# A change to a kernel

A Trainium2 kernel in raw Bass. Each change is traced through the code before it is run; then its result is given, and at the end why.

## The inputs

From the reference program:

~~~python
kernel_name = 'mk_gnn_ffn_d1_gnn_r8_1b421a'
~~~

The reference program's inputs, by name, type and shape:

~~~text
x: float32 [6250, 256]
src: int32 [100000]
dst: int32 [100000]
edge_weight: float32 [100000]
edge_weight_n2: float32 [100000]
L0_gnn_gamma: float32 [256]
L0_gnn_beta: float32 [256]
L0_gnn_W_in: float32 [256, 256]
L0_gnn_b_in: float32 [256]
L0_gnn_W_out: float32 [256, 256]
L0_gnn_b_out: float32 [256]
L0_gnn_W_x2i: float32 [512, 512]
L0_gnn_b_x2i: float32 [512]
L0_gnn_W_h2h: float32 [256, 512]
L0_ffn_router_w1: float32 [256, 128]
L0_ffn_router_b1: float32 [128]
L0_ffn_router_w2: float32 [128, 6]
L0_ffn_router_b2: float32 [6]
L0_ffn_expert_w1: float32 [6, 256, 256]
L0_ffn_expert_b1: float32 [6, 256]
L0_ffn_expert_w2: float32 [6, 256, 256]
L0_ffn_expert_b2: float32 [6, 256]
L0_ffn_expert_w3: float32 [6, 256, 256]
L0_ffn_expert_b3: float32 [6, 256]
~~~

## The kernel

This version passes the check below. Parts that the changes do not touch are left out, as marked.

~~~python
from contextlib import ExitStack
import concourse.bass as bass
from concourse import mybir
P = 128
N = 6250
E = 100000
D = 256
H = D // P
EPS = 1e-5
NT = -(-N // P)
NP = NT * P
TAIL = N - (NT - 1) * P
BLK = 7
# ... lines 14 to 24 left out
GN = 448
ST = 4
GP = GN // ST
GROUPS = -(-N // GN)
NE = 6
ROWX = D + 2
REG = 6400
STEPS = 2 * GROUPS * GN // P + NE
# ... lines 33 to 39 left out
def reached(eng, sem, value):
    if not isinstance(value, int) or value > 0:
        eng.wait_ge(sem, value)
# ... lines 43 to 48 left out
def tile_at(x, i):
    return x[:, i, :] if isinstance(i, int) else x[:, bass.ds(i, 1), :].rearrange("p a d -> p (a d)")
def persistent(nc, ctx):
    def sb(name, shape, dt=F32):
        return ctx.enter_context(nc.sbuf_tensor(name, shape, dt))
    return {
        "ident": sb("ident", [P, P]),
        "eps": sb("eps", [P, 1]),
        "wx": sb("wx", [P, 2 * H, 2 * D]),
        "wh": sb("wh", [P, H, 2 * D]),
# ... lines 59 to 72 left out
        "accT": sb("accT", [P, H, ACCW]),
        "we": sb("we", [P, 3, NE, H, D]),
        "far": sb("far", [1, 1], I32),
        "prior": sb("prior", [P, NE, NE]),
    }
def for_edges(nc, ctx):
    def sb(name, shape, dt=F32):
        return ctx.enter_context(nc.sbuf_tensor(name, shape, dt))
# ... lines 81 to 89 left out
def normalise_nodes(nc, c, bank, a, dram, z_out):
    with ExitStack() as ctx:
        def sb(name, shape, dt=F32):
            return ctx.enter_context(nc.sbuf_tensor(name, shape, dt))
        def sem(name):
            return nc.alloc_semaphore("n_" + name)
        X = c["accT"][:].rearrange("p h n -> p (h n)")[:, 0:NT * D].rearrange("p (t d) -> p t d", d=D)
        XN = sb("XN", [P, BLK, D])
# ... lines 98 to 164 left out
        def _(sp):
# ... lines 166 to 172 left out
            for name, src in (
                ("gamma", a["L0_gnn_gamma"].rearrange("(k p) -> p k", p=P)),
                ("beta", a["L0_gnn_beta"].rearrange("(k p) -> p k", p=P)),
                ("wx", a["L0_gnn_W_x2i"].rearrange("(k p) n -> p k n", p=P)),
                ("wh", a["L0_gnn_W_h2h"].rearrange("(k p) n -> p k n", p=P)),
# ... lines 178 to 223 left out
        def _(act):
# ... lines 225 to 233 left out
            def transposed(t, j):
                act.wait_ge(xT_s, t + 1)
                nc.scalar.copy(c["xlT"][:, :, bass.ds(t * P, P)],
# ... lines 237 to 263 left out
        def _(pe):
            pe.wait_ge(consts, 2)
            def edges():
                pe.wait_ge(wn_s, 2)
                for ch in range(EC):
                    if ch >= 2:
                        pe.wait_ge(edge_c, ch - 1)
                    for k, v in enumerate((srcf, rel, iwn, own)):
                        last = nc.tensor.transpose(bank[ch % 2][:, k * P:(k + 1) * P], v[:, ch, :], c["ident"][:])
                    last.then_inc(edge_T, 1)
                for ch in range(EC):
                    last = nc.tensor.transpose(bank[2 + ch // 4][0:1, (ch % 4) * P:(ch % 4 + 1) * P], least[:, ch:ch + 1], c["ident"][:])
                last.then_inc(base_T, 1)
# ... lines 277 to 279 left out
            def block_turn(i, q):
                for j in range(BLK):
                    pe.wait_ge(xn_s, BLK * i + j + 1)
                    reached(pe, xTc_s, BLK * i + j - 3)
                    for h in range(H):
                        mm = nc.tensor.transpose(bank[4 + j % 4][:, h * P:(h + 1) * P], XN[:, j, h * P:(h + 1) * P], c["ident"][:])
                    mm.then_inc(xT_s, 1)
            block_turns(pe, block_turn, edges)
        @block.vector
        def _(dve):
            nc.vector.memset(X[:, NT - 1, :], 0.0).then_inc(tail_z, 1)
            def edges():
# ... lines 292 to 297 left out
                nc.vector.tensor_tensor(rel, dstf, least[:].unsqueeze(2).to_broadcast([P, EC, P]), ALU.subtract).then_inc(rel_s, 1)
# ... lines 299 to 302 left out
                nc.vector.tensor_tensor(iwn, wrow[:, 0], near, ALU.mult).then_inc(wn_s, 1)
                nc.vector.tensor_tensor(own, wrow[:, 1], near, ALU.mult).then_inc(wn_s, 1)
                dve.wait_ge(wn_s, 2)
                nc.vector.tensor_tensor(iwf, wrow[:, 0], iwn, ALU.subtract).then_inc(wf_s, 1)
                nc.vector.tensor_tensor(owf, wrow[:, 1], own, ALU.subtract).then_inc(wf_s, 1)
            def feature_stats(i):
                dve.wait_ge(xTc_s, BLK * i + BLK)
                half = BLK * P // 2
                for h in range(H):
                    for k in range(2):
                        width = half if not isinstance(i, int) or i < NB - 1 or k == 0 else N - (2 * NB - 1) * half
                        nc.vector.bn_stats(fstat[:, h, bass.ds(2 * i + k, 1), :].rearrange("p a s -> p (a s)"),
                                           c["xlT"][:, h, bass.ds((2 * i + k) * half, width)]).then_inc(fst, 1)
            def block_turn(i, q):
# ... lines 317 to 325 left out
                for j in range(BLK):
                    mm = nc.vector.bn_aggr(mv[:, j, :], stats[:, j, :])
                mm.then_inc(mv_s, 1)
# ... lines 329 to 332 left out
                nc.vector.scalar_tensor_tensor(out=nmr[:], in0=mv[:, :, 0], scalar=-1.0, in1=rstd[:],
                                               op0=ALU.mult, op1=ALU.mult).then_inc(rs_s, 1)
# ... lines 335 to 349 left out
            nc.vector.tensor_tensor(c["scale"][:], frs[:], c["gamma"][:], ALU.mult).then_inc(fsc, 1)
            dve.wait_ge(fsc, 1)
            nc.vector.tensor_tensor(fms[:], fmv[:, :, 0], c["scale"][:], ALU.mult).then_inc(fms_s, 1)
            dve.wait_ge(fms_s, 1)
            nc.vector.tensor_tensor(c["shift"][:], c["beta"][:], fms[:], ALU.subtract).then_inc(fsc, 1)
def transform_nodes(nc, c, bank, a, dram, z_out):
    with ExitStack() as ctx:
        def sb(name, shape, dt=F32):
            return ctx.enter_context(nc.sbuf_tensor(name, shape, dt))
        def sem(name):
            return ctx.enter_context(nc.semaphore(name))
        hT = sb("hT", [P, BLK, H, P])
# ... lines 362 to 372 left out
        def _(pool):
            nc.gpsimd.memset(c["accT"][:].rearrange("p h n -> p (h n)"), 0.0).then_inc(acc_z, 1)
            pool.wait_ge(acc_z, 1)
            pool.wait_ge(z_out, 16 * 4)
        def node_turns(eng, step):
            def body(i, first, last):
# ... lines 379 to 382 left out
        def _(act):
            def step(i, j, t, first):
                reached(act, mm_s, t - BLK + 1)
                for h in range(H):
                    mm = nc.scalar.activation(hT[:, j, h, :], c["xlT"][:, h, bass.ds(t * P, P)], ACT.Identity,
                                              bias=c["shift"][:, h:h + 1], scale=c["scale"][:, h:h + 1])
                mm.then_inc(h_s, 1)
            node_turns(act, step)
        @block.tensor
        def _(pe):
            def step(i, j, t, first):
                pe.wait_ge(h_s, t + 1)
                reached(pe, f_s, t - BLK + 1)
                for h in range(H):
                    mm = nc.tensor.matmul(bank[j][:], hT[:, j, h, :], c["wio"][:, h, :], start=(h == 0), stop=(h == H - 1))
                mm.then_inc(mm_s, 1)
            node_turns(pe, step)
        @block.vector
        def _(dve):
            dve.wait_ge(b_in, 32)
            def step(i, j, t, first):
# ... lines 404 to 407 left out
                nc.vector.tensor_tensor(F[:, j, :], bank[j][:], bio[:], ALU.add).then_inc(f_s, 1)
            node_turns(dve, step)
        @block.sync
        def _(sp):
            for k, name in enumerate(("L0_gnn_b_in", "L0_gnn_b_out")):
                sp.dma_start(bio[:, k * D:(k + 1) * D], a[name].rearrange("(a d) -> a d", a=1).partition_broadcast(P)).then_inc(b_in, 16)
            def step(i, j, t, first):
                sp.wait_ge(f_s, t + 1)
                sp.dma_start(dram["Fin"][bass.ds(t * P, P), :], F[:, j, 0:D]).then_inc(out_in[j], 16)
                sp.dma_start(dram["Fout"][bass.ds(t * P, P), :], F[:, j, D:2 * D]).then_inc(out_out[j], 16)
# ... lines 418 to 421 left out
def sum_over_edges(nc, c, bank, a, dram):
    with ExitStack() as ctx:
        def sb(name, shape, dt=F32):
            return ctx.enter_context(nc.sbuf_tensor(name, shape, dt))
        def sem(name):
            return ctx.enter_context(nc.semaphore(name))
# ... lines 428 to 432 left out
        G = sb("G", [P, BODY, D])
# ... lines 434 to 458 left out
        def edge_turns(eng, quad_step, tile_step):
            def body(i, first, last):
                for q in range(2):
                    quad_step(i, q, 2 * i + q, first and q == 0, last and q == 1)
                    for u in range(QUAD):
                        tile_step(i, q, u, BODY * i + QUAD * q + u, first, last)
            turns(eng, TURNS, body, peel_last=True)
        @block.sync
        def _(sp):
            def tile_step(i, q, u, t, first, last):
                reached(sp, o_s, t - QUAD + 1)
                base = sp.value_load(c["base"][0:1, bass.ds(t, 1)], min_val=0, max_val=N - 1)
                sp.dma_start(W[:, u, :], dram["Fout"][bass.ds(base, P), :]).then_inc(w_in[u], 16)
            def turn(i, first, last):
                for j in range(BODY):
                    tile_step(i, j // QUAD, j % QUAD, BODY * i + j, first, last)
            turn(0, True, False)
            for n in range(3):
                start = 1 + NE * n
                with sp.Fori(start, start + NE) as i:
                    turn(i, False, False)
                    sp.dma_start(c["we"][:, n, bass.ds(i - start, 1)].rearrange("p a k d -> p (a k) d"),
                                 a[f"L0_ffn_expert_w{n + 1}"][bass.ds(i - start, 1)].rearrange("a (k p) d -> p (a k) d", p=P)
# ... lines 482 to 487 left out
        def _(pool):
            def gather(j):
                pool.indirect_dma_start(G[:, j, :], None, dram["Fin"],
                                        bass.IndirectOffsetOnAxis(ap=gsrc[:, j // QUAD, j % QUAD:j % QUAD + 1], axis=0)
                                        ).then_inc(g_in[j], 16)
            def scatter(j, t):
# ... lines 494 to 496 left out
                pool.indirect_dma_start(dram[f"T{j % 2}"],
                                        bass.IndirectOffsetOnAxis(ap=sdst[:, j // QUAD, j % QUAD:j % QUAD + 1], axis=0),
                                        O[:, j, :], None, compute_op=ALU.add).then_inc(t_out[j % 2], 16)
            def quad_step(i, q, Q, first, last):
                if not last:
# ... lines 502 to 504 left out
            def tile_step(i, q, u, t, first, last):
                if not (last and q == 1):
# ... lines 507 to 521 left out
        def _(act):
            def stage_quad(Q, q):
                nc.scalar.copy(stage[:, q], c["col"][:, bass.ds(QUAD * Q, QUAD), :])
                nc.scalar.copy(gsrc[:, q], c["col"][:, bass.ds(QUAD * Q, QUAD), 0:1].rearrange("p t a -> p (t a)")).then_inc(stage_s, 1)
            def quad_step(i, q, Q, first, last):
                if last:
# ... lines 528 to 539 left out
            def tile_step(i, q, u, t, first, last):
# ... lines 541 to 549 left out
        def _(pe):
# ... lines 551 to 556 left out
            def quad_step(i, q, Q, first, last):
                if not last:
# ... lines 559 to 564 left out
            def tile_step(i, q, u, t, first, last):
# ... lines 566 to 569 left out
                for h in range(H):
                    mm = nc.tensor.matmul(bank[2 + j % 2][:, h * P:(h + 1) * P], G[:, j, h * P:(h + 1) * P],
                                          place_w[:, j % 2, :], start=True, stop=True)
                mm.then_inc(a_s, 1)
# ... lines 574 to 582 left out
        def _(dve):
            def quad_step(i, q, Q, first, last):
                dve.wait_ge(stage_s, Q + 1)
            def add_sums(j, t):
                dve.wait_ge(a_s, t + 1)
                reached(dve, add_s, t)
                base = dve.value_load(c["base"][0:1, bass.ds(t, 1)], min_val=0, max_val=N - 1)
                at = c["accT"][:, :, bass.ds(base, P)]
                nc.vector.tensor_tensor(at, bank[2 + j % 2][:, 0:D].rearrange("p (h n) -> p h n", h=H), at, ALU.add).then_inc(add_s, 1)
            def tile_step(i, q, u, t, first, last):
# ... lines 593 to 595 left out
                nc.vector.tensor_scalar(place_w[:, j % 2, :], c["iota"][:], s[:, 1:2], s[:, 2:3], ALU.is_equal, ALU.mult)
# ... lines 597 to 600 left out
                nc.vector.tensor_scalar(same[:, j % 2, :], srcs, s[:, 0:1], s[:, 3:4], ALU.is_equal, ALU.mult)
                nc.vector.scalar_tensor_tensor(out=cnt_junk[:, j % 2, :], in0=srcs, scalar=s[:, 0:1], in1=c["below"][:],
                                               op0=ALU.is_equal, op1=ALU.mult, accum_out=seen[:, q, u:u + 1]).then_inc(same_s, 1)
                if not (first and j == 0):
                    add_sums((j - 1) % BODY, t - 1)
                if u == QUAD - 1:
# ... lines 607 to 610 left out
                    nc.vector.scalar_tensor_tensor(out=moved[:, q], in0=seen[:, q], scalar=1.0, in1=c["spare"][:],
                                                   op0=ALU.min, op1=ALU.mult).then_inc(cl_s, 1)
# ... lines 613 to 617 left out
def sum_far_edges(nc, c, bank, dram):
    with ExitStack() as ctx:
        def sb(name, shape, dt=F32):
            return ctx.enter_context(nc.sbuf_tensor(name, shape, dt))
        def sem(name):
            return ctx.enter_context(nc.semaphore(name))
# ... lines 624 to 626 left out
        G = sb("far_G", [P, 2, D])
# ... lines 628 to 649 left out
        def if_far(eng, body, fold, before=lambda: None):
# ... lines 651 to 662 left out
        def _(sp):
            def tile_step(t, first):
                reached(sp, t_out[0], 16 * t)
                reached(sp, t_out[1], 16 * t)
                sp.dma_start(edge[:].unsqueeze(2), dram["slow"][:, bass.ds(t * P, P)].rearrange("k (p a) -> p k a", a=1)).then_inc(e_in, 16)
            def fold(t):
# ... lines 669 to 672 left out
                sp.dma_start(G[:, 0, :], dram["TA"][bass.ds(t * P, P), :]).then_inc(f_in, 16)
            if_far(sp, tile_step, fold)
        @block.vector
        def _(dve):
            def tile_step(t, first):
# ... lines 678 to 680 left out
                for k in range(2):
                    row = bank[k][:, 0:P]
                    nc.vector.tensor_scalar(same[:, k, :], row, edge[:, 1 - k:2 - k], edge[:, 2 + k:3 + k], ALU.is_equal, ALU.mult)
                    nc.vector.scalar_tensor_tensor(out=junk[:], in0=row, scalar=edge[:, 1 - k:2 - k], in1=c["below"][:],
                                                   op0=ALU.is_equal, op1=ALU.mult, accum_out=seen[:, k:k + 1]).then_inc(same_s, 1)
                    dve.wait_ge(same_s, 2 * t + 1 + k)
                nc.vector.scalar_tensor_tensor(out=moved[:], in0=seen[:], scalar=1.0, in1=c["spare"][:, 0:2],
                                               op0=ALU.min, op1=ALU.mult).then_inc(moved_s, 1)
# ... lines 689 to 691 left out
            def fold(t):
                dve.wait_ge(fT_s, t + 1)
                at = c["accT"][:, :, bass.ds(t * P, P)]
                nc.vector.tensor_tensor(at, bank[4][:, 0:D].rearrange("p (h n) -> p h n", h=H), at, ALU.add).then_inc(fa_s, 1)
            if_far(dve, tile_step, fold)
        @block.gpsimd
        def _(pool):
            def tile_step(t, first):
                pool.wait_ge(gidx_s, t + 1)
                pool.sem_inc(held, 1)
                for k, table in enumerate(("Fin", "Fout")):
                    pool.indirect_dma_start(G[:, k, :], None, dram[table],
                                            bass.IndirectOffsetOnAxis(ap=gidx[:, k:k + 1], axis=0)).then_inc(g_in[k], 16)
# ... lines 705 to 707 left out
                for k, table in enumerate(("TA", "T0")):
                    pool.indirect_dma_start(dram[table], bass.IndirectOffsetOnAxis(ap=sidx[:, k:k + 1], axis=0),
                                            O[:, k, :], None, compute_op=ALU.add).then_inc(t_out[k], 16)
                for k in range(2):
                    pool.wait_ge(t_out[k], 16 * t + 16)
            def clear():
                nc.gpsimd.memset(O[:], 0.0).then_inc(z_s, 1)
                pool.wait_ge(z_s, 1)
                for n in range(0, ROWS, 2 * P):
                    pool.dma_start(dram["TA"][n:n + 2 * P].rearrange("(p r) d -> p (r d)", p=P),
                                   O[:].rearrange("p r d -> p (r d)")).then_inc(z_out, 16)
                pool.wait_ge(z_out, 16 * ROWS // (2 * P))
                pool.sem_inc(z_s, 1)
            if_far(pool, tile_step, lambda t: pool.wait_ge(fa_s, t + 1), clear)
        @block.tensor
        def _(pe):
            def tile_step(t, first):
                pe.wait_ge(e_in, 16 * t + 16)
                for k in range(2):
                    nc.tensor.transpose(bank[k][:, 0:P], edge[:, 1 - k:2 - k].to_broadcast([P, P]), c["ident"][:]).then_inc(bc_s, 1)
                pe.wait_ge(same_s, 2 * t + 2)
                for k in range(2):
                    pe.wait_ge(g_in[k], 16 * t + 16)
                    nc.tensor.matmul(bank[2 + k][:, 0:D], same[:, k, :], G[:, k, :], start=True, stop=True).then_inc(mm_s, 1)
            def fold(t):
                pe.wait_ge(f_in, 16 * t + 16)
                reached(pe, fa_s, t)
                for h in range(H):
                    mm = nc.tensor.transpose(bank[4][:, h * P:(h + 1) * P], G[:, 0, h * P:(h + 1) * P], c["ident"][:])
                mm.then_inc(fT_s, 1)
            if_far(pe, tile_step, fold)
        @block.scalar
        def _(act):
            def tile_step(t, first):
                for k in range(2):
                    act.wait_ge(mm_s, 2 * t + 1 + k)
                    nc.scalar.copy(O[:, k, :], bank[2 + k][:, 0:D]).then_inc(o_s, 1)
            if_far(act, tile_step, lambda t: act.wait_ge(fa_s, t + 1), lambda: act.wait_ge(z_s, 2))
def start_of(g):
    return min(GN * g, N - GN) if isinstance(g, int) else GN * g
def group_turns(eng, turn):
    turn(0, 0)
    with eng.Fori(0, (GROUPS - 4) // 2) as i:
        turn(2 * i + 1, 1)
        turn(2 * i + 2, 0)
    for g in range(GROUPS - 3, GROUPS + 1):
        turn(g, g % 2)
def has(g, n):
    return not isinstance(g, int) or 0 <= g + n < GROUPS
def gate_nodes(nc, c, bank, a, dram):
    with ExitStack() as ctx:
        def sb(name, shape, dt=F32):
            return ctx.enter_context(nc.sbuf_tensor(name, shape, dt))
        def sem(name):
            return ctx.enter_context(nc.semaphore(name))
        T3 = [GP, ST, NE]
        T4 = [GP, ST, NE, NE]
        xg = sb("xg", [GP, 2, ST, D])
        tg = sb("tg", [GP, 2, ST, D])
        aT = sb("aT", [P, 2, H, GN])
        hT = sb("hTg", [P, 2, H, GN])
        gate = sb("gate", [P, H, GN])
        new = sb("new", [P, H, GN])
        yT = sb("yT", [P, H, GN])
        rhT = sb("rhT", [P, GN])
        pay = sb("pay", [GP, 2, ST, ROWX])
        stats = sb("lstats", [GP, ST, 6])
        mv = sb("lmv", [GP, ST, 2])
        sd = sb("lsd", [GP, ST])
        rstd = sb("lrstd", [GP, ST])
        lg = sb("lg", T3)
        lg2 = sb("lg2", T3)
        pexp = sb("pexp", T3)
        pr = sb("pr", T3)
        m1 = sb("m1", [GP, ST])
        s1 = sb("s1", [GP, ST])
        r1 = sb("r1", [GP, ST])
        m2 = sb("m2", [GP, ST])
        s2 = sb("s2", [GP, ST])
        r2 = sb("r2", [GP, ST])
        pd = sb("pd", T3)
        pex = sb("pex", T3)
        pse = sb("pse", T3)
        gt = sb("gt", T4)
        eq = sb("eq", T4)
        rank = sb("rank", T3)
        sel = sb("sel", T3, BF16)
        one = sb("one", [GP, 2, ST, NE])
        tmp = sb("tmp", [GP, 2, ST, NE])
        tmp2 = sb("tmp2", [GP, 2, ST, NE])
        slot = sb("slot", T3)
        slotf = sb("slotf", [GP, 2, ST])
        sloti = sb("sloti", [GP, 2, ST], I32)
        wsum = sb("wsum", [GP, 2, ST])
        tri = sb("tri", [GP, GP], BF16)
        ones = sb("ones", [GP, P], BF16)
        node = sb("node", [GP, ST])
        fresh = sb("fresh", [GP, ST])
        held = sem("held4")
        k_s = sem("k_s")
        k2_s = sem("k2_s")
        x_in = [sem(f"gx_in{q}") for q in range(2)]
        t_in = sem("gt_in")
        ts_s = sem("ts_s")
        tT_s = sem("tT_s")
        ao_s = sem("ao_s")
        h_s = sem("gh_s")
# ... lines 815 to 820 stand in the diff
        x1_out = [sem(f"x1_out{q}") for q in range(2)]
        mv_s = sem("lmv_s")
        sd_s = sem("lsd_s")
        y_s = sem("y_s")
        y2_s = sem("y2_s")
        yT_s = sem("yT_s")
        yTc_s = sem("yTc_s")
        r_s = sem("r_s")
        rh_s = sem("rh_s")
        lg_s = sem("lg_s")
        l2_s = sem("l2_s")
        e1_s = sem("e1_s")
        pd_s = sem("pd_s")
        e2_s = sem("e2_s")
        sel_s = sem("sel_s")
        cum_s = sem("cum_s")
        pay_s = sem("pay_s")
        y_out = sem("y_out")
        fill_s = sem("fill_s")
        block = ctx.enter_context(nc.Block())
        def rows_of(t, s):
            return t[bass.ds(s, GN), :].rearrange("(j p) d -> p j d", p=GP)
        def three(col):
            return col.unsqueeze(2).to_broadcast(T3)
        @block.sync
        def _(sp):
            def load_tables(g):
                reached(sp, tT_s, H * g)
                for n in range(2):
                    sp.dma_start(tg[:, n], rows_of(dram[f"T{n}"], start_of(g))).then_inc(t_in, 16)
            def load_x(g, q):
                if not isinstance(g, int):
                    sp.wait_ge(x1_out[q], 8 * (g - q))
                    sp.sem_inc(held, 1)
                elif g >= 2:
                    sp.wait_ge(x1_out[q], 16 * (g // 2))
                reached(sp, y_s, ST * (g - 1))
                sp.dma_start(xg[:, q], rows_of(a["x"], start_of(g))).then_inc(x_in[q], 16)
            def stores(g, q):
                sp.wait_ge(x1_s, 2 * (g + 1))
                if isinstance(g, int) and g == GROUPS - 1:
                    sp.wait_ge(x1_out[1 - q], 16 * (GROUPS // 2))
                sp.dma_start(rows_of(dram["x1"], start_of(g)), xg[:, q]).then_inc(x1_out[q], 16)
            def turn(g, q):
                if has(g, 1):
                    load_tables(g + 1)
                if has(g, -1):
                    stores(g - 1, 1 - q)
                if has(g, 1):
                    load_x(g + 1, 1 - q)
            load_tables(0)
            load_x(0, 0)
            group_turns(sp, turn)
            for q in range(2):
                sp.wait_ge(x1_out[q], 16 * (GROUPS // 2))
        @block.gpsimd
        def _(pool):
            nc.gpsimd.memset(tri[:], 1.0).then_inc(k_s, 1)
            nc.gpsimd.memset(ones[:], 1.0).then_inc(k_s, 1)
            nc.gpsimd.memset(fresh[:], 1.0).then_inc(k_s, 1)
            nc.gpsimd.memset(c["count"][:], 0.0).then_inc(k_s, 1)
            nc.gpsimd.iota(node[:], pattern=[[GP, ST]], base=-GN, channel_multiplier=1, allow_small_or_imprecise_dtypes=True).then_inc(k_s, 1)
            nc.gpsimd.iota(c["region"][:], pattern=[[0, ST], [REG, NE]], base=0, channel_multiplier=0, allow_small_or_imprecise_dtypes=True).then_inc(k_s, 1)
            pool.wait_ge(k_s, 6)
            nc.gpsimd.affine_select(out=tri[:], in_=tri[:], compare_op=ALU.is_gt, fill=0.0, base=0,
                                    pattern=[[1, GP]], channel_multiplier=-1).then_inc(k2_s, 1)
            nc.gpsimd.affine_select(out=fresh[:], in_=fresh[:], compare_op=ALU.is_ge, fill=0.0, base=-(GROUPS * GN - N),
                                    pattern=[[GP, ST]], channel_multiplier=1).then_inc(k2_s, 1)
            def add_tables(g):
                pool.wait_ge(t_in, 32 * (g + 1))
                nc.gpsimd.tensor_tensor(tg[:, 0], tg[:, 0], tg[:, 1], ALU.add).then_inc(ts_s, 1)
            def scatters(g):
                pool.wait_ge(pay_s, g + 1)
                pool.sem_inc(held, 1)
                for k in range(2):
                    for j in range(ST):
                        pool.indirect_dma_start(dram["Y"], bass.IndirectOffsetOnAxis(ap=sloti[:, k, j:j + 1], axis=0),
                                                pay[:, k, j, :], None).then_inc(y_out, 16)
            def turn(g, q):
                if has(g, -1):
                    pool.wait_ge(y_s, ST * g)
                    pool.sem_inc(held, 1)
                    nc.gpsimd.tensor_copy(pay[:, 1, :, 0:D], pay[:, 0, :, 0:D]).then_inc(y2_s, 1)
                if has(g, 1):
                    add_tables(g + 1)
                if has(g, -1):
                    scatters(g - 1)
            add_tables(0)
            group_turns(pool, turn)
            pool.wait_ge(y_out, 16 * 2 * ST * GROUPS)
        @block.scalar
        def _(act):
            def head(g, q):
                reached(act, gnn_s, g - 1)
                for h in range(H):
                    nc.scalar.activation(hT[:, q, h, :], c["xlT"][:, h, bass.ds(start_of(g), GN)], ACT.Identity,
                                         bias=c["shift"][:, h:h + 1], scale=c["scale"][:, h:h + 1]).then_inc(h_s, 1)
                for h in range(H):
                    act.wait_ge(tT_s, H * g + 1 + h)
                    nc.scalar.copy(aT[:, q, h, :], bank[2 + h][:, 0:GN]).then_inc(ao_s, 1)
            def gates(g, m):
                act.wait_ge(g_s, 2 * H * g + m + 1)
                if m == 0:
                    reached(act, gnn_s, g)
                if m == H:
                    reached(act, gT_s, ST * g)
                nc.scalar.activation((gate if m < H else new)[:, m % H, :], bank[4 + m][:, 0:GN],
                                     ACT.Sigmoid if m < H else ACT.Tanh, bias=c["bx"][:, m:m + 1]).then_inc(act_s, 1)
            def turn(g, q):
                now, tail = has(g, 0), has(g, -1)
                if now:
                    gates(g, 0)
                if tail:
                    act.wait_ge(mv_s, g)
                    nc.scalar.activation(sd[:], mv[:, :, 1], ACT.Sqrt, bias=c["eps"][0:GP]).then_inc(sd_s, 1)
                if now:
                    gates(g, 1)
                if tail:
                    for h in range(H):
                        act.wait_ge(yT_s, H * (g - 1) + h + 1)
                        nc.scalar.copy(yT[:, h, :], bank[h][:, 0:GN]).then_inc(yTc_s, 1)
                if now:
                    gates(g, 2)
                if tail:
                    act.wait_ge(r_s, g)
                    nc.scalar.activation(rhT[:], bank[0][:, 0:GN], ACT.Relu, bias=c["br1"][:]).then_inc(rh_s, 1)
                if has(g, 1):
                    head(g + 1, 1 - q)
                if tail:
                    act.wait_ge(l2_s, g)
                    nc.scalar.activation(pexp[:], lg2[:], ACT.Exp).then_inc(e1_s, 1)
                    act.wait_ge(pd_s, g)
                    nc.scalar.activation(pex[:], pd[:], ACT.Exp).then_inc(e2_s, 1)
                if now:
                    gates(g, 3)
            head(0, 0)
            group_turns(act, turn)
        @block.tensor
        def _(pe):
            def tables(g):
                pe.wait_ge(ts_s, g + 1)
                for h in range(H):
                    for j in range(ST):
# ... lines 964 to 983 stand in the diff
                    gates(g, q, 0)
                if tail:
                    pe.wait_ge(gnn_s, g)
                    reached(pe, yTc_s, H * (g - 1))
                    reached(pe, pay_s, g - 1)
                    for j in range(ST):
                        for h in range(H):
                            mm = nc.tensor.transpose(bank[j // 2][0:GP, (j % 2) * D + h * P:(j % 2) * D + (h + 1) * P],
                                                     new[:, h, j * GP:(j + 1) * GP], c["ident"][:])
# ... lines 993 to 998 stand in the diff
                    for h in range(H):
                        for j in range(ST):
# ... lines 1001 to 1007 stand in the diff
                        mm = nc.tensor.matmul(bank[0][:, 0:GN], c["wr1"][:, k, :], yT[:, k, :], start=(k == 0), stop=(k == H - 1))
                    mm.then_inc(r_s, 1)
                if has(g, 1):
                    reached(pe, ao_s, H * g + H)
                    tables(g + 1)
                if tail:
                    pe.wait_ge(rh_s, g)
                    for j in range(ST):
                        mm = nc.tensor.matmul(bank[1][0:GP, j * NE:(j + 1) * NE], rhT[:, j * GP:(j + 1) * GP], c["wr2"][:], start=True, stop=True)
                    mm.then_inc(lg_s, 1)
                if now:
                    gates(g, q, 3)
                if tail:
                    pe.wait_ge(sel_s, g)
                    for j in range(ST):
                        for i in range(j + 1):
                            nc.tensor.matmul(bank[0][0:GP, j * NE:(j + 1) * NE], (tri if i == j else ones)[:, 0:GP], sel[:, i, :],
                                             start=(i == 0), stop=(i == j))
                    for i in range(ST):
                        mm = nc.tensor.matmul(bank[0][0:GP, ST * NE:(ST + 1) * NE], ones[:, 0:GP], sel[:, i, :], start=(i == 0), stop=(i == ST - 1))
                    mm.then_inc(cum_s, 1)
            pe.wait_ge(k2_s, 2)
            tables(0)
# ... lines 1031 to 1038 stand in the diff
                    count[0] += 1
# ... lines 1040 to 1049 stand in the diff
                    dve.wait_ge(x_in[q], 8 * (g - q) + 16)
                for j in range(0, ST, 2):
                    dve.wait_ge(gT_s, ST * g + j + 2)
                    x2 = xg[:, q, j:j + 2, :]
                    nc.vector.tensor_tensor(x2, x2, bank[j // 2][0:GP, :].rearrange("p (j d) -> p j d", j=2), ALU.add).then_inc(x1_s, 1)
                dve.wait_ge(x1_s, 2 * (g + 1))
                for j in range(ST):
                    mm = nc.vector.bn_stats(stats[:, j, :], xg[:, q, j, :])
                mm.then_inc(v, 1)
                count[0] += 1
                dve.wait_ge(v, OWN * g + count[0])
                dve.sem_inc(held, 1)
                for j in range(ST):
                    mm = nc.vector.bn_aggr(mv[:, j, :], stats[:, j, :])
                mm.then_inc(mv_s, 1)
                dve.wait_ge(sd_s, g + 1)
                link(nc.vector.reciprocal(rstd[:], sd[:]))
                reached(dve, y_out, 16 * 2 * ST * g)
                for j in range(ST):
                    nc.vector.tensor_scalar(pay[:, 0, j, 0:D], xg[:, q, j, :], mv[:, j, 0:1], rstd[:, j:j + 1], ALU.subtract, ALU.mult).then_inc(y_s, 1)
                dve.wait_ge(lg_s, g + 1)
                link(nc.vector.tensor_tensor(lg[:], bank[1][0:GP, 0:ST * NE].rearrange("p (j e) -> p j e", e=NE),
                                             c["br2"][0:GP, :].unsqueeze(1).to_broadcast(T3), ALU.add))
                link(nc.vector.tensor_reduce(m1[:], lg[:], AX.X, ALU.max))
                nc.vector.tensor_tensor(lg2[:], lg[:], three(m1[:]), ALU.subtract).then_inc(l2_s, 1)
                dve.wait_ge(e1_s, g + 1)
                link(nc.vector.tensor_reduce(s1[:], pexp[:], AX.X, ALU.add))
                link(nc.vector.reciprocal(r1[:], s1[:]))
                link(nc.vector.tensor_tensor(pr[:], pexp[:], three(r1[:]), ALU.mult))
                link(nc.vector.tensor_reduce(m2[:], pr[:], AX.X, ALU.max))
                nc.vector.tensor_tensor(pd[:], pr[:], three(m2[:]), ALU.subtract).then_inc(pd_s, 1)
                other = pr[:].unsqueeze(2).to_broadcast(T4)
                own = pr[:].unsqueeze(3).to_broadcast(T4)
                nc.vector.tensor_tensor(gt[:], other, own, ALU.is_gt)
                link(nc.vector.tensor_tensor(eq[:], other, own, ALU.is_equal))
                link(nc.vector.tensor_tensor(eq[:], eq[:], c["prior"][0:GP].unsqueeze(1).to_broadcast(T4), ALU.mult))
                link(nc.vector.tensor_tensor(gt[:], gt[:], eq[:], ALU.add))
                link(nc.vector.tensor_reduce(rank[:], gt[:], AX.X, ALU.add))
                nc.vector.tensor_scalar(sel[:], rank[:], 2.0, None, ALU.is_lt).then_inc(sel_s, 1)
                for k in range(2):
                    mm = nc.vector.tensor_scalar(one[:, k], rank[:], float(k), None, ALU.is_equal)
                link(mm)
                dve.wait_ge(e2_s, g + 1)
                link(nc.vector.tensor_tensor(tmp[:], one[:], pex[:].unsqueeze(1).to_broadcast([GP, 2, ST, NE]), ALU.mult))
                link(nc.vector.tensor_reduce(wsum[:], tmp[:], AX.X, ALU.add))
                link(nc.vector.tensor_tensor(s2[:], wsum[:, 0], wsum[:, 1], ALU.add))
# ... lines 1096 to 1101 stand in the diff
                nc.vector.tensor_tensor(c["count"][0:GP, :], c["count"][0:GP, :], bank[0][0:GP, ST * NE:(ST + 1) * NE], ALU.add)
                link(nc.vector.tensor_tensor(tmp2[:], one[:], slot[:].unsqueeze(1).to_broadcast([GP, 2, ST, NE]), ALU.mult))
                link(nc.vector.tensor_reduce(slotf[:], tmp2[:], AX.X, ALU.add))
                nc.vector.tensor_copy(sloti[:], slotf[:])
                dve.wait_ge(y2_s, g + 1)
                step = float(N - GN - GN * (GROUPS - 2)) if last else float(GN)
                if last:
                    aside = float(ROWS - (N - GN))
                    link(nc.vector.tensor_scalar(node[:], node[:], step + aside, None, ALU.add))
                    link(nc.vector.scalar_tensor_tensor(out=node[:], in0=fresh[:], scalar=-aside, in1=node[:], op0=ALU.mult, op1=ALU.add))
                else:
                    link(nc.vector.tensor_scalar(node[:], node[:], step, None, ALU.add))
                nc.vector.tensor_copy(pay[:, 0, :, D + 1], node[:])
                nc.vector.tensor_copy(pay[:, 1, :, D + 1], node[:])
                nc.vector.tensor_tensor(pay[:, 0, :, D], wsum[:, 0], r2[:], ALU.mult)
# ... lines 1117 to 1122 stand in the diff
            group_turns(dve, turn)
def run_experts(nc, c, bank, a, dram, out):
    with ExitStack() as ctx:
        def sb(name, shape, dt=F32):
            return ctx.enter_context(nc.sbuf_tensor(name, shape, dt))
        def sem(name):
            return ctx.enter_context(nc.semaphore(name))
        S = STEPS
        tl = sb("tl", [P, NE])
        tli = sb("tli", [P, NE], I32)
        cnti = sb("cnti", [P, NE], I32)
        endm = sb("endm", [P, NE, NE])
        first = sb("first", [P, NE])
        end = sb("end", [P, NE])
        stepf = sb("stepf", [1, S])
        over = sb("over", [1, S, NE])
        jump = sb("jump", [1, S, NE])
        ex = sb("ex", [1, S])
        jm = sb("jm", [1, S])
        row = sb("row", [1, S])
        exi = sb("exi", [1, S], I32)
        rowi = sb("rowi", [1, S], I32)
        b3 = sb("b3", [P, NE, D])
        padt = sb("padt", [P, ROWX])
        yt = sb("yt", [P, 4, ROWX])
        pair = sb("pair", [P, 4, 2])
        yT = sb("yTe", [P, 2, H, P])
        z1 = sb("z1", [P, D])
        h1 = sb("h1", [P, H, P])
        z2 = sb("z2", [P, D])
        h2 = sb("h2", [P, H, P])
        z3 = sb("z3", [P, D])
        O = sb("Oe", [P, 4, D])
        oid = sb("oid", [P, 4], I32)
        p_s = sem("ep_s")
        v = sem("ev")
        tab_s = sem("tab_s")
        pad_out = sem("pad_out")
        b_in = sem("b_in")
        y_in = [sem(f"ey_in{n}") for n in range(4)]
        A_s = sem("A_s")
        Ac_s = sem("Ac_s")
        B_s = sem("B_s")
        Bc_s = sem("Bc_s")
        C_s = sem("C_s")
        Cc_s = sem("Cc_s")
        D_s = sem("D_s")
        Dc_s = sem("Dc_s")
        E_s = sem("E_s")
        Ec_s = sem("Ec_s")
        F_s = sem("F_s")
        Fz_s = sem("Fz_s")
        Fc_s = sem("Fc_s")
        held = sem("held5")
        o_out = sem("eo_out")
        out_s = sem("out_s")
        block = ctx.enter_context(nc.Block())
        def step_turns(eng, turn):
            head, loops = 6, (S - 3 - 6) // 4
# ... lines 1182 to 1189 left out
        def several(eng, s):
            if eng.engine in (mybir.EngineType.Pool, mybir.EngineType.SP):
                return None
            return nc.values_load_multi_w_load_instructions(exi[0:1, bass.ds(s, 6)], engines=(eng.engine,),
# ... lines 1194 to 1196 left out
        def expert(eng, s):
            return eng.value_load(exi[0:1, bass.ds(s, 1)], min_val=0, max_val=NE - 1)
        @block.gpsimd
        def _(pool):
# ... lines 1201 to 1204 left out
            def turn(s, n, experts):
                if live(s - 2):
# ... lines 1207 to 1210 left out
                    pool.indirect_dma_start(dram["x1"], bass.IndirectOffsetOnAxis(ap=oid[:, m:m + 1], axis=0),
                                            O[:, m, :], None, compute_op=ALU.add).then_inc(o_out, 16)
            step_turns(pool, turn)
        @block.sync
        def _(sp):
# ... lines 1216 to 1221 left out
            for e in range(NE):
                used = sp.value_load(cnti[0:1, e:e + 1], min_val=0, max_val=GROUPS * GN)
                sp.dma_start(dram["Y"][bass.ds(used + e * REG, P), :], padt[:]).then_inc(pad_out, 16)
            sp.wait_ge(pad_out, 16 * (NE + 3))
            def load(s, m):
                reached(sp, Ac_s, s - 3)
                r = sp.value_load(rowi[0:1, bass.ds(s, 1)], min_val=0, max_val=NE * REG)
                sp.dma_start(yt[:, m, :], dram["Y"][bass.ds(r, P), :]).then_inc(y_in[m], 16)
# ... lines 1230 to 1240 left out
        def _(pe):
            def transposes(b, src, s, sem_out):
                for h in range(H):
                    mm = nc.tensor.transpose(bank[b][:, h * P:(h + 1) * P], src[:, h * P:(h + 1) * P], c["ident"][:])
                mm.then_inc(sem_out, 1)
            def layer(b, n, src, e, sem_out):
                for k in range(H):
                    w = c["we"][:, n].rearrange("p e h d -> p e (h d)")[:, bass.ds(e, 1), k * D:(k + 1) * D].rearrange("p a d -> p (a d)")
                    mm = nc.tensor.matmul(bank[b][:, 0:D], src[:, k, :], w, start=(k == 0), stop=(k == H - 1))
                mm.then_inc(sem_out, 1)
# ... lines 1251 to 1287 left out
        def _(act):
            def relu(b, to, bias, e):
                for h in range(H):
                    mm = nc.scalar.activation(to[:, h, :], bank[b][:, h * P:(h + 1) * P], ACT.Relu,
                                              bias=c[bias][:, bass.ds(e, 1), h:h + 1].rearrange("p a b -> p (a b)"))
                return mm
# ... lines 1294 to 1316 left out
        def _(dve):
            count = [0]
            def link(ins):
                count[0] += 1
                ins.then_inc(v, 1)
                dve.wait_ge(v, count[0])
# ... lines 1323 to 1325 left out
            link(nc.vector.tensor_scalar(tl[0:1], c1, 1.0 / P, 127.0 / P - 0.5 + 0.5 / P, ALU.mult, ALU.add))
# ... lines 1327 to 1329 left out
            link(nc.vector.tensor_tensor(endm[0:1], c["prior"][0:1], tl[0:1].unsqueeze(1).to_broadcast([1, NE, NE]), ALU.mult))
            link(nc.vector.tensor_reduce(first[0:1], endm[0:1], AX.X, ALU.add))
            link(nc.vector.tensor_tensor(end[0:1], first[0:1], tl[0:1], ALU.add))
            steps = stepf[:].unsqueeze(2).to_broadcast([1, S, NE])
            link(nc.vector.tensor_tensor(over[:], steps, end[0:1].unsqueeze(1).to_broadcast([1, S, NE]), ALU.is_ge))
            link(nc.vector.tensor_reduce(ex[:], over[:], AX.X, ALU.add))
            link(nc.vector.tensor_tensor(jump[:], over[:], tl[0:1].unsqueeze(1).to_broadcast([1, S, NE]), ALU.mult))
            link(nc.vector.tensor_reduce(jm[:], jump[:], AX.X, ALU.add))
            link(nc.vector.tensor_tensor(row[:], stepf[:], jm[:], ALU.subtract))
            link(nc.vector.tensor_scalar(row[:], row[:], float(P), None, ALU.mult))
            link(nc.vector.scalar_tensor_tensor(out=row[:], in0=ex[:], scalar=float(REG), in1=row[:], op0=ALU.mult, op1=ALU.add))
# ... lines 1341 to 1343 left out
            def turn(s, n, experts):
# ... lines 1345 to 1352 left out
                if live(s - 2):
# ... lines 1354 to 1356 left out
                    nc.vector.tensor_tensor(z3[:], bank[5][:, 0:D], b3[:, bass.ds(e, 1), :].rearrange("p a d -> p (a d)"), ALU.add).then_inc(Fz_s, 1)
# ... lines 1358 to 1360 left out
                    nc.vector.tensor_scalar(O[:, m, :], z3[:], pair[:, m, 0:1], None, ALU.mult)
# ... lines 1362 to 1401 left out
~~~

## The check

Each version is built for the chip and then run in the instruction-level simulator with its race detector on. The run must end, and the outputs must be finite and agree with the reference within bounds. A version can fail by a data race, a semaphore race, a deadlock, NaN or inf, wrong values, a read of memory that it has not written, or a refusal by the build. The simulator fills memory that was never written with NaN and refuses most reads of bytes that still belong to an earlier tile.

## Change 1, to the kernel above

~~~diff
--- before.py
+++ after.py
@@ -815,6 +815,7 @@
         g_s = sem("g_s")
         act_s = sem("act_s")
         v = sem("v")
+        ns_s = sem("ns_s")
         gnn_s = sem("gnn_s")
         gT_s = sem("gT_s")
         x1_s = sem("x1_s")
@@ -964,20 +965,20 @@
                         mm = nc.tensor.transpose(bank[2 + h][:, j * GP:(j + 1) * GP], tg[:, 0, j, h * P:(h + 1) * P],
                                                  c["ident"][0:GP, 0:GP])
                     mm.then_inc(tT_s, 1)
-            def gates(g, q, m):
+            def gates(g, q, m, parts=(0, 1, 2)):
                 o = bank[4 + m][:, 0:GN]
                 if m == 0:
                     pe.wait_ge(h_s, H * (g + 1))
                     pe.wait_ge(ao_s, H * (g + 1))
-                reached(pe, act_s, 2 * H * (g - 1) + m + 1)
-                w, wh = c["wx"], c["wh"]
-                for k in range(H):
-                    nc.tensor.matmul(o, wh[:, k, m * P:(m + 1) * P], hT[:, q, k, :], start=(k == 0), stop=False)
-                for k in range(H):
-                    nc.tensor.matmul(o, w[:, k, m * P:(m + 1) * P], c["accT"][:, k, bass.ds(start_of(g), GN)], start=False, stop=False)
-                for k in range(H):
-                    mm = nc.tensor.matmul(o, w[:, H + k, m * P:(m + 1) * P], aT[:, q, k, :], start=False, stop=(k == H - 1))
-                mm.then_inc(g_s, 1)
+                if parts[0] == 0:
+                    reached(pe, act_s, 2 * H * (g - 1) + m + 1)
+                for part in parts:
+                    for k in range(H):
+                        w = (c["wh"][:, k], c["wx"][:, k], c["wx"][:, H + k])[part]
+                        x = (hT[:, q, k, :], c["accT"][:, k, bass.ds(start_of(g), GN)], aT[:, q, k, :])[part]
+                        mm = nc.tensor.matmul(o, w[:, m * P:(m + 1) * P], x, start=(part == 0 and k == 0), stop=(part == 2 and k == H - 1))
+                if parts[-1] == 2:
+                    mm.then_inc(g_s, 1)
             def turn(g, q):
                 now, tail = has(g, 0), has(g, -1)
                 if now:
@@ -993,6 +994,7 @@
                         mm.then_inc(gT_s, 1)
                 if now:
                     gates(g, q, 1)
+                    gates(g, q, 2, (0, 1))
                 if tail:
                     pe.wait_ge(x1_s, 2 * g)
                     pe.wait_ge(y_s, ST * g)
@@ -1001,7 +1003,7 @@
                             mm = nc.tensor.transpose(bank[h][:, j * GP:(j + 1) * GP], pay[:, 0, j, h * P:(h + 1) * P], c["ident"][0:GP, 0:GP])
                         mm.then_inc(yT_s, 1)
                 if now:
-                    gates(g, q, 2)
+                    gates(g, q, 2, (2,))
                 if tail:
                     pe.wait_ge(yTc_s, H * g)
                     for k in range(H):
@@ -1031,8 +1033,17 @@
             group_turns(pe, turn)
         @block.vector
         def _(dve):
-            OWN = 24
+            OWN = 22
             region = c["region"][0:GP].rearrange("p (j e) -> p j e", e=NE)
+            def new_state(g, q, h):
+                dve.wait_ge(act_s, 2 * H * g + H + h + 1)
+                nc.vector.tensor_tensor(hT[:, q, h], hT[:, q, h], new[:, h], ALU.subtract).then_inc(ns_s, 1)
+                dve.wait_ge(ns_s, 2 * H * g + 2 * h + 1)
+                nc.vector.tensor_tensor(hT[:, q, h], hT[:, q, h], gate[:, h], ALU.mult).then_inc(ns_s, 1)
+                dve.wait_ge(ns_s, 2 * H * g + 2 * h + 2)
+                mm = nc.vector.tensor_tensor(new[:, h], new[:, h], hT[:, q, h], ALU.add)
+                if h == H - 1:
+                    mm.then_inc(gnn_s, 1)
             def tail(g, q):
                 count = [0]
                 def link(ins):
@@ -1040,10 +1051,7 @@
                     ins.then_inc(v, 1)
                     dve.wait_ge(v, OWN * g + count[0])
                 last = isinstance(g, int) and g == GROUPS - 1
-                dve.wait_ge(act_s, 2 * H * (g + 1))
-                link(nc.vector.tensor_tensor(hT[:, q], hT[:, q], new[:], ALU.subtract))
-                link(nc.vector.tensor_tensor(hT[:, q], hT[:, q], gate[:], ALU.mult))
-                nc.vector.tensor_tensor(new[:], new[:], hT[:, q], ALU.add).then_inc(gnn_s, 1)
+                new_state(g, q, 1)
                 if isinstance(g, int):
                     dve.wait_ge(x_in[q], 16 * (g // 2 + 1))
                 else:
@@ -1096,6 +1104,8 @@
                 link(nc.vector.reciprocal(r2[:], s2[:]))
                 if last:
                     link(nc.vector.tensor_tensor(r2[:], r2[:], fresh[:], ALU.mult))
+                if not last:
+                    new_state(g + 1, 1 - q, 0)
                 dve.wait_ge(cum_s, g + 1)
                 link(nc.vector.tensor_tensor(slot[:], bank[0][0:GP, 0:ST * NE].rearrange("p (j e) -> p j e", e=NE), region, ALU.add))
                 link(nc.vector.tensor_tensor(slot[:], slot[:], c["count"][0:GP, :].unsqueeze(1).to_broadcast(T3), ALU.add))
@@ -1117,6 +1127,7 @@
                 nc.vector.tensor_tensor(pay[:, 1, :, D], wsum[:, 1], r2[:], ALU.mult).then_inc(pay_s, 1)
                 assert last or count[0] == OWN, count
             dve.wait_ge(k2_s, 2)
+            new_state(0, 0, 0)
             def turn(g, q):
                 if has(g, -1):
                     tail(g - 1, 1 - q)
~~~

### Trace

1. The hunks in order.
- Semaphore `ns_s` is added.
- PE `gates` takes `parts`. Part 0 is `wh` x `hT`, part 1 `wx` x `accT`, part 2 `wx` x `aT`. The `act_s` wait goes with part 0 and the `g_s` increment with part 2. Output banks are 4 to 7.
- PE `turn`: gate 2 is cut in two. Parts 0 and 1 go before the `x1_s`/`y_s` waits, part 2 after the `yT` transposes.
- DVE: `OWN` goes from 24 to 22. `new_state(g, q, h)` updates `hT[:, q, h]` and `new[:, h]`, reading `gate[:, h]`.
- `tail`: the `act_s` wait of `2 * H * (g + 1)` and three whole-width operations become `new_state(g, q, 1)`.
- `tail`: before the `cum_s` wait, `new_state(g + 1, 1 - q, 0)` runs unless `last`.
- `new_state(0, 0, 0)` runs before `group_turns`.

2. Semaphore counts, with H = 2. `ns_s` gains 2 per call and 4 per group. For g = 0 the waits are 1, 2 (h = 0) then 3, 4 (h = 1). For g = 1 they are 5, 6 then 7, 8. DVE order is (0,0), then in `tail(0)` (0,1) and (1,0), then in `tail(1)` (1,1), so the targets are met in order by a single engine. Removing two `link` calls gives 24 - 2 = 22 = `OWN`. `gnn_s` still rises once per group, on the h = 1 addition.

3. Does the `act_s` target name the right gate? `new_state(g, q, h)` waits for 4g + 3 + h. ACT increments `act_s` at m = 0, 1, 2, 3, giving 4g + m + 1. So h = 0 means gates 0, 1, 2 are activated, and h = 1 means all four. That is enough for `gate[:, 0]`, `new[:, 0]`, `gate[:, 1]` and `new[:, 1]` as produced by ACT.

4. The split accumulation in bank 6. `start` is true only for part 0, k = 0, and `stop` only for part 2, k = 1. Between the halves PE writes `bank[h]`, that is banks 0 and 1, so no other group clears bank 6's bits. The Trainium skill's PSUM page says that a first-matmul flag clears only the bank it writes. ACT reads bank 6 after `g_s`, which follows part 2. The split accumulation holds.

5. Deadlock in the early call? In `tail(g)` the DVE waits for `act_s` 4(g+1) + 3. It has already passed `e2_s` g + 1, and ACT issues that after `gates(g + 1, 2)` in the same turn. For g = 0 initially, `new_state(0, 0, 0)` needs gates 0 to 2 of group 0, and in turn 0 these need nothing from the DVE. No cycle appears.

6. Who else uses `hT[:, q, 0]`? The old code waited for `act_s` 4(g+1) before the subtraction into `hT[:, q]`. That wait also proved that PE had finished all four gates, because ACT's gate 3 waits for `g_s` 4g + 4. The new h = 0 path waits only for 4g + 3. Yet `gates(g, q, 3)` still issues part 0 with `x = hT[:, q, k, :]` for k = 0 and 1. Is the gate-3 read ordered before the DVE write by anything else?

7. First trip, g = 0. PE in turn 0 issues `gates(0,0,0)`, `(1)`, `(2,(0,1))`, `(2,(2,))`, then `reached(pe, ao_s, 2)` and `tables(1)`, which waits for `ts_s` 2, then `gates(0,0,3)`. The DVE passes `k2_s` 2 and enters `new_state(0, 0, 0)`, waiting for `act_s` 3. ACT's gate 2 activation provides that from `g_s` 3.
- From there the DVE executes `tensor_tensor(hT[:, q, h], hT[:, q, h], new[:, h], ALU.subtract)` on `hT[:, 0, 0]`.
- PE still has eight transposes of `tables(1)` and possibly a wait on the table loads ahead of gate 3's read of `hT[:, 0, 0]`.
- `g_s` 3 comes before gate 3 in PE order, so it does not cover gate 3. In the other direction, gate 3's own wait is `reached(pe, act_s, 0)`, which is skipped, and neither `ao_s` nor `ts_s` comes from the DVE update.
Neither access is ordered against the other, so this is a write-after-read conflict on SBUF with nothing closing it.

8. Middle trip, `tail(g)` in turn g + 1, with group g + 1 in slot 1 - q. PE order is the `lg_s` matmuls, `gates(g + 1, ·, 3)`, then the wait on `sel_s` and the matmuls ending in `cum_s`.
- The DVE waits for `lg_s`, `e1_s` and `e2_s`, all of which can be reached without gate 3. ACT runs both Exp calls before `gates(g, 3)`.
- The DVE wait that would cover gate 3 is `cum_s` g + 1, since PE issues those matmuls after gate 3. The diff puts `new_state(g + 1, 1 - q, 0)` just above that wait, so it does not help here.
In practice gate 3 often finishes early in this trip, but no increment proves it.

9. Last trip. With `last` the early call is skipped, and `new_state(13, 1, 1)` waits for `act_s` 4·13 + 4 = 56, which covers gate 3. Every h = 1 call is safe for the same reason; each h = 0 call lacks this cover.

10. Other buffers. ACT's `head(g + 1)` writes the other `hT` slot after `gnn_s` g, and the h = 1 addition follows the h = 0 addition on the DVE with waits between. `gate` is overwritten at m = 0 only after `gnn_s` g. `new[:, 0]` is overwritten after `gT_s`, which follows the transposes. The operands are fp32 SBUF slices starting at partition 0, which VectorE may take. No second fault shows in the printed lines.

11. Weighing. The one fault is that the DVE overwrites `hT[:, q, 0]` while `gates(g, q, 3)` on PE has yet to read it, unordered on every schedule from group 0 on. When the write lands first, gate 3 would also use altered state and give finite wrong values, but the detector should meet the unordered pair first. The forecast is a data race.

Verdict before the run: it fails with a data race (chance of passing: 3 in 100).

### Result

The version failed with a data race.

~~~text
RaceCondition: Single-core race (core 0)
WRITE(hTg) without proper synchronization with prior op READ(hTg) which is PE instruction #4187, but this WRITE is only synchronized with PE instructions through #4178.
Prior Instruction I-5092 :  PE Matmult out=[dt.float32@bank7_set:[[512, 128], [1, 448]]] in=[dt.float32@hTg_set:[[1792, 128], [1, 448]], dt.float32@wh_set+384:[[1024, 128], [1, 128]]] start_tensor_calc=True stop_tensor_calc=False tile_size=(128, 128) tile_position=(0, 0) 
Current Instruction I-5631 : DVE TensorTensor wait:S[act_s]>=3 out=[dt.float32@hTg_set:[[1792, 128], [1, 448]]] in=[dt.float32@hTg_set:[[1792, 128], [1, 448]], dt.float32@new_set:[[896, 128], [1, 448]]] op=AluOpType.subtract  update:S[ns_s]++1
~~~

## Trying a fix

Steps 6 and 7 found this fault. The DVE subtract I-5631, waiting only for `act_s` >= 3, writes `hTg` while its knowledge of PE ends at #4178; #4187 is gate 3's first `wh` matmul into bank 7. The early update needs a destination that gate 3 never reads; idle `rhT` supplies it.

~~~diff
--- before.py
+++ after.py
@@ -1038,9 +1038,10 @@
             def new_state(g, q, h):
                 dve.wait_ge(act_s, 2 * H * g + H + h + 1)
-                nc.vector.tensor_tensor(hT[:, q, h], hT[:, q, h], new[:, h], ALU.subtract).then_inc(ns_s, 1)
+                diff = rhT[:] if h == 0 else hT[:, q, h]
+                nc.vector.tensor_tensor(diff, hT[:, q, h], new[:, h], ALU.subtract).then_inc(ns_s, 1)
                 dve.wait_ge(ns_s, 2 * H * g + 2 * h + 1)
-                nc.vector.tensor_tensor(hT[:, q, h], hT[:, q, h], gate[:, h], ALU.mult).then_inc(ns_s, 1)
+                nc.vector.tensor_tensor(diff, diff, gate[:, h], ALU.mult).then_inc(ns_s, 1)
                 dve.wait_ge(ns_s, 2 * H * g + 2 * h + 2)
-                mm = nc.vector.tensor_tensor(new[:, h], new[:, h], hT[:, q, h], ALU.add)
+                mm = nc.vector.tensor_tensor(new[:, h], new[:, h], diff, ALU.add)
                 if h == H - 1:
                     mm.then_inc(gnn_s, 1)
~~~

The early call now only reads `hT`, as gate 3 does. It takes `rhT` after `lg_s` and `e1_s`, which follow its last use; the next Relu into `rhT` follows `r_s`, which PE reaches only after the next `y_s`. The h = 1 half keeps `hT` behind all four gates. Counts, space and arithmetic stay the same. The remaining risk is a second fault hidden by the first, perhaps in the split gate or the early waits. Chance of passing: 88 in 100.

The patched version passed the check.

The pass bears out the cause and the reuse of `rhT` together; the patched version was not run on a chip. The patch cures the fault, keeping both early calls and the split gate 2, and gives up no overlap. The forecast's "takes `rhT` after `lg_s` and `e1_s`" holds for the calls in `tail`; `new_state(0, 0, 0)` has neither wait and runs before the first Relu into `rhT`. No other place needs mending.

## Why change 1 failed

The deciding rule comes from the code and the message: no wait joins the two accesses. The original kernel had the same in-place subtraction, but its wait for `act_s` 4(g + 1) covered gate 3's reads as well as its result. The Trainium skill's big-picture page says that engines run independently and that unsynchronised access to the same memory is a real hazard, so a chip could compute gate 3 from altered state (not run).

The trace in hindsight. The forecast was right. Steps 6 and 7 decided it, and step 7 found the group-0 pair that the message names. Recounted: the `act_s` targets are 3 and 4 for group 0, `OWN` is 22, and the last group's h = 1 wait is 56. The patched version keeps the early calls and the split gate 2, so its pass is consistent with steps 4 and 5. Step 8's "In practice gate 3 often finishes early" is a guess. The trace named no second fault, and none showed once the first was gone.

To carry over. When an in-place update is split and moved earlier under a smaller wait, list every other engine's remaining reads of the overwritten operand, since the old larger wait may have covered readers as well as the producer.
